# A change to a kernel

A Trainium2 kernel in raw Bass. Each change is traced through the code before it is run; then its result is given, and at the end why.

## The inputs

From the reference program:

~~~python
kernel_name = 'mk_vit_tower_d1_tok_img768_r4_97742f'
~~~

The reference program's inputs, by name, type and shape:

~~~text
x: float32 [64, 4, 137, 137]
L0_tok_W: float32 [192, 676]
L0_tok_b: float32 [192]
L0_tok_pos_emb: float32 [121, 192]
L0_attn_Wq: float32 [192, 192]
L0_attn_Wk: float32 [192, 192]
L0_attn_bk: float32 [192]
L0_attn_Wv: float32 [192, 192]
L0_attn_bv: float32 [192]
L0_attn_gq: float32 [192]
L0_attn_gk: float32 [192]
L0_attn_Wo: float32 [192, 192]
L0_attn_bo: float32 [192]
L0_ffn_Wr: float32 [8, 192]
L0_ffn_W1: float32 [8, 768, 192]
L0_ffn_b1: float32 [8, 768]
L0_ffn_W2: float32 [8, 192, 768]
L0_ffn_b2: float32 [8, 192]
L0_ffn_sW1: float32 [768, 192]
L0_ffn_sb1: float32 [768]
L0_ffn_sW2: float32 [192, 768]
L0_ffn_sb2: float32 [192]
~~~

## The kernel

This version passes the check below. Parts that the changes do not touch are left out, as marked.

~~~python
from contextlib import ExitStack
import concourse.bass as bass
from concourse import mybir
F32 = mybir.dt.float32
F32R = mybir.dt.float32r
U32 = mybir.dt.uint32
ALU = mybir.AluOpType
ACT = mybir.ActivationFunctionType
AX = mybir.AxisListType.X
P = 128
B = 64
N = 121
T = B * N
D = 192
DH = D // 2
NH = 12
HD = 16
NG = NH // 4
NE = 8
H = 768
MH = H // P
KE = 6
# ... lines 23 to 25 left out
GROUPS = 4
TS = GROUPS * P
CAP = T + TS
NSLOT = (2 * T + NE * (TS - 1)) // TS
NTHR = -(-T // TS)
SH = 16
SR = T // SH // GROUPS
# ... lines 33 to 36 left out
TAB = 16
C_ID = 0
C_TRI = C_ID + P
C_IOTA = C_TRI + P
C_CAP = C_IOTA + NE
# ... lines 42 to 44 left out
C_BIAS = C_LE + NE * NE
C_END = C_BIAS + 1
# ... lines 47 to 49 left out
        self.fixed = least is None
        self.least = 4 * (q if self.fixed else least) + off
        self.n = 4 * q + off
        self.m4, self.m2, self.pair = off % 4, off % 2, (off // 2) % 2
        self.quad = q + off // 4
        self.half = 2 * q + off // 2
    def valid(self):
        return not self.fixed or 0 <= self.n < B
    def since(self, k):
        assert self.fixed or self.least >= k
        return self.least >= k
class Slot:
    def __init__(self, q, off, least=None):
        self.fixed = least is None
        self.least = 2 * (q if self.fixed else least) + off
        self.n = 2 * q + off
        self.par = off % 2
        self.half = q + off // 2
        self.routed = self.least < NSLOT
        self.k = self.n - NSLOT
        self.khalf = self.half - NSLOT // 2
        self.wn = self.n if self.routed else NSLOT
        self.wpar = self.par if self.routed else 0
        self.whalf = self.half if self.routed else NSLOT // 2
        self.rows = P if self.routed else SE
        self.cols = GROUPS * self.rows
    def valid(self):
        return not self.fixed or 0 <= self.n < NALL
    def weights(self):
        return self.least <= NSLOT
    def since(self, k):
        assert self.fixed or self.least >= k or not self.routed or k > NSLOT
        return self.least >= k
    def tokens(self, rows):
        return rows[bass.ds(self.k * (SR * GROUPS), SR * GROUPS), :].rearrange("(p g) d -> p g d", g=GROUPS)
def build(nc, a):
    ctx = ExitStack()
    with ctx:
        def sb(name, shape, dt=F32, c=ctx):
            return c.enter_context(nc.sbuf_tensor(name, shape, dt))
        def sem(name):
            return ctx.enter_context(nc.semaphore(name))
        banks = [ctx.enter_context(nc.psum_tensor(f"bank{i}", [P, 512], F32)) for i in range(8)]
# ... lines 93 to 95 left out
        xs_rows = nc.dram_tensor("xs_rows", [NE * CAP, D], F32, kind="Internal").ap()
# ... lines 97 to 100 left out
        consts = sb("consts", [P, C_END])
# ... lines 102 to 107 left out
        zrow = sb("zrow", [1, NE], U32)
        w1raw = sb("w1raw", [P, W1C])
        w2raw = sb("w2raw", [P, W2C])
        b1 = sb("b1", [P, 2, MH])
# ... lines 112 to 115 left out
        hf = sb("hf", [P, 2, TS])
        ysb = sb("ysb", [P, 2, GROUPS, D])
        ztile = sb("ztile", [P, GROUPS * D])
# ... lines 119 to 123 left out
        step8 = sb("step8", [P, NE])
# ... lines 125 to 155 left out
        qT = sb("qT", [P, 2, NG, N], F32, one)
        kT = sb("kT", [P, 2, NG, N], F32, one)
        vsb = sb("vsb", [N, 2, D], F32, one)
        vn = sb("vn", [N, 2, NH, 32], F32, one)
        negmax = sb("negmax", [N, 2, NH], F32, one)
        rowsum = sb("rowsum", [N, 2, NH], F32, one)
        rinv = sb("rinv", [N, 2, NH], F32, one)
        probs = sb("probs", [N, 2, NH, N], F32, one)
# ... lines 164 to 180 left out
        hh = sb("hh", [P, 2, MH, TS], F32R)
        hl = sb("hl", [P, 2, MH, TS], F32R)
        acc = sb("acc", [SR, 2, GROUPS, D])
        ye = sb("ye", [SR, 2, 2, GROUPS, D])
        mrow = sb("mrow", [SR, 2, GROUPS, 4])
        gidx = sb("gidx", [SR, 2, GROUPS, 2], U32)
        behind = sb("behind", [SR, GROUPS, 2, NE - 1])
        moved = sb("moved", [SR, GROUPS, 2])
        gate = sb("gate", [SR, 2, 5, GROUPS])
        ld_w = sem("ld_w")
        ld_x = [sem(f"ld_x{i}") for i in range(2)]
        st_h2 = [sem(f"st_h2{i}") for i in range(2)]
        st_xf = [sem(f"st_xf{i}") for i in range(4)]
        st_meta = [sem(f"st_meta{i}") for i in range(2)]
        scat = [sem(f"scat{i}") for i in range(4)]
        ps_emb, ps_q, ps_k, ps_av, ps_qk, ps_v, ps_sc, ps_xfT, ps_xlnT, ps_wo, ps_lg, ps_pre = (
            sem(n) for n in ("ps_emb", "ps_q", "ps_k", "ps_av", "ps_qk", "ps_v", "ps_sc", "ps_xfT",
                             "ps_xlnT", "ps_wo", "ps_lg", "ps_pre"))
        sb_q, sb_k, sb_v, sb_oT, sb_xfT, sb_xlnT, exps = (
            sem(n) for n in ("sb_q", "sb_k", "sb_v", "sb_oT", "sb_xfT", "sb_xlnT", "exps"))
        d_ln1, d_qk, d_max, d_v, d_ln2, d_lg, d_route = (
            sem(n) for n in ("d_ln1", "d_qk", "d_max", "d_v", "d_ln2", "d_lg", "d_route"))
        p_rs1, p_rsq, p_rs2, p_hx = (sem(n) for n in ("p_rs1", "p_rsq", "p_rs2", "p_hx"))
        dve_passed, pool_passed = sem("dve_passed"), sem("pool_passed")
# ... lines 205 to 212 stand in the diff
        d_idx, a_gate, d_gate, d_acc = (sem(n) for n in ("d_idx", "a_gate", "d_gate", "d_acc"))
        LN1, QKN, LN2, ROUTE = 5, 7, 5, 15
        def phase1_over(eng):
            for i in range(4):
                eng.wait_ge(scat[i], 32 * B // 4)
                eng.wait_ge(st_xf[i], 16 * B // 4)
            for i in range(2):
                eng.wait_ge(st_h2[i], 16 * B // 2)
                eng.wait_ge(st_meta[i], 16 * B // 4)
            eng.wait_ge(exps, NH * B)
            eng.wait_ge(sb_xfT, B)
            eng.wait_ge(ps_cnt, 1)
            eng.wait_ge(d_route, ROUTE * B // 2)
            eng.wait_ge(p_rs2, B)
        def slots(eng, step):
# ... lines 228 to 231 left out
            def loop(q0, q1):
                with eng.Fori(q0, q1) as q:
                    for u in range(2):
                        step(lambda d, q=q, u=u: Slot(q, u + d, q0))
            straight(-2, 1)
            loop(1, NSLOT // 2 - 2)
            straight(NSLOT // 2 - 2, NSLOT // 2 + 1)
            loop(NSLOT // 2 + 1, NALL // 2 - 2)
            straight(NALL // 2 - 2, NALL // 2)
        def phase2_sp(sp):
            sp.wait_ge(d_tab, TAB)
            sp.wait_ge(init_p, 7)
            for i in range(4):
                sp.wait_ge(scat[i], 32 * B // 4)
            for e in range(NE):
                row = sp.value_load(zrow[0:1, e:e + 1], min_val=0, max_val=NE * CAP - TS)
                sp.dma_start(xs_rows[bass.ds(row, TS), :].rearrange("(p g) d -> p (g d)", g=GROUPS), ztile[:])\
                    .then_inc(st_zero, 16)
            sp.wait_ge(st_zero, 16 * NE)
            for i in range(4):
                sp.wait_ge(st_xf[i], 16 * B // 4)
            for i in range(2):
                sp.wait_ge(st_h2[i], 16 * B // 2)
                sp.wait_ge(st_meta[i], 16 * B // 4)
            phase1_over(sp)
            def entry(c, s, most):
                return sp.value_load(table[0:1, c, bass.ds(s.n, 1)], min_val=0, max_val=most)
            def of_expert(s, of):
                return of[bass.ds(entry(1, s, NE - 1), 1)] if s.routed else of[NE:NE + 1]
            def step(at):
                s = at(3)
                if s.valid():
                    if s.routed:
                        src = xs_rows[bass.ds(entry(0, s, NE * CAP - TS), TS), :]
                    if s.since(2):
                        sp.wait_ge(d_xs, 2 * (s.n - 2) + 2)
                    if s.routed:
                        sp.dma_start(xr[:, s.par], src.rearrange("(p g) d -> p g d", g=GROUPS))\
                            .then_inc(ld_xr[s.par], 16)
                    else:
                        sp.dma_start(xr[0:SR, s.par], s.tokens(xf_rows)).then_inc(ld_xr[s.par], 16)
                if s.valid() and s.weights():
                    of = of_expert(s, a["w1"])
                    if s.since(1):
                        sp.wait_ge(w1_lo, 2 * s.n)
                    sp.dma_start(w1raw[:], of.rearrange("e p c -> p (e c)")).then_inc(ld_w1, 16)
                if s.valid() and not s.routed:
                    if s.since(NSLOT + 2):
                        sp.wait_ge(d_idx, 5 * (s.k - 2) + 5)
                    sp.dma_start(mrow[:, s.par], s.tokens(meta_rows)).then_inc(ld_meta[s.par], 16)
                s = at(2)
                if s.valid() and s.weights():
                    of = of_expert(s, a["w2"])
                    if s.since(1):
                        sp.wait_ge(w2_hi, 2 * s.n)
                        sp.wait_ge(w2_lo, 2 * s.n)
                    sp.dma_start(w2raw[:], of.rearrange("e p c -> p (e c)")).then_inc(ld_w2, 16)
                s = at(3)
# ... lines 290 to 296 stand in the diff
                if s.valid() and s.routed:
                    dst = y_rows[bass.ds(s.n * TS, TS), :]
                    sp.wait_ge(d_y, 2 * GROUPS * (s.n + 1))
                    sp.dma_start(dst.rearrange("(p g) d -> p g d", g=GROUPS), ysb[:, s.par]).then_inc(st_y[s.par], 16)
                elif s.valid():
                    sp.wait_ge(d_out, 2 * s.k + 2)
                    sp.dma_start(s.tokens(a["out"]), ysb[0:SR, s.par]).then_inc(st_y[s.par], 16)
                s = at(2)
                if s.valid() and s.weights():
                    of = of_expert(s, a["b2"])
                    if s.since(2):
                        sp.wait_ge(d_y, 2 * GROUPS * (s.n - 1))
                    sp.dma_start(b2[:, s.par], of.rearrange("e p c -> p (e c)"))\
                        .then_inc(ld_b2[s.par], 16)
                if s.valid() and not s.routed:
                    if s.since(NSLOT + 2):
                        sp.wait_ge(d_out, 2 * (s.k - 2) + 2)
                    sp.dma_start(acc[:, s.par], s.tokens(h2_rows)).then_inc(ld_h2[s.par], 16)
            slots(sp, step)
            for i in range(2):
                sp.wait_ge(st_y[i], 16 * NALL // 2)
        def phase2_pe(pe):
            pe.wait_ge(d_route, ROUTE * B // 2)
            pe.wait_ge(sb_xlnT, B)
            pe.matmul(cnt_ps, ones[0:N, :], cmask[:, 0, 0], start=True, stop=True).then_inc(ps_cnt, 1)
            phase1_over(pe)
            pe.wait_ge(init_v, 4)
            def step(at):
                s = at(1)
                if s.valid():
                    pe.wait_ge(sb_T, 3 * s.n + 3)
                    pe.wait_ge(w1_hi, 3 * s.wn + 3)
# ... lines 329 to 343 stand in the diff
                            pe.wait_ge(sb_T, 3 * (s.n - 1) + c + 1)
                        for g in range(GROUPS):
                            mm = pe.transpose(banks[5 + c][:, g * s.rows:(g + 1) * s.rows].bitcast(F32R),
                                              xsplit[0:s.rows, g, c * P:(c + 1) * P], identr[0:s.rows, 0:s.rows])
# ... lines 348 to 357 stand in the diff
                            pe.wait_ge(d_y, 2 * GROUPS * (s.n - 1) + 2 * (g + GROUPS - 1))
                        out = banks[3 + g % 2][0:s.rows]
                        def high(k):
                            return pe.matmul(out[:, 0:2 * D], hh[:, s.par, k, g * s.rows:(g + 1) * s.rows],
                                             w2s[:, s.wpar, k].rearrange("p j d -> p (j d)"),
                                             start=k == 0, stop=k == MH - 1)
                        high(0)
                        for k in range(MH):
                            pe.matmul(out[:, 0:D], hl[:, s.par, k, g * s.rows:(g + 1) * s.rows],
                                      w2s[:, s.wpar, k, 0], start=False, stop=False)
# ... lines 368 to 373 stand in the diff
            def step(at):
                def w1_high(n):
                    s = at(2)
                    if s.valid() and s.weights():
                        if n == 0:
                            act.wait_ge(ld_w1, 16 * s.n + 16)
                            if s.since(2):
                                act.wait_ge(ps_h, MH * (s.n - 2) + MH)
                                act.wait_ge(w1_lo, 2 * (s.n - 2) + 2)
                        act.activation(w1h[:, s.par, n * H:(n + 1) * H], w1raw[:, n * H:(n + 1) * H], ACT.Copy)\
                            .then_inc(w1_hi, 1)
                def w2_high(n):
                    s = at(1)
                    if s.valid() and s.weights():
                        if n == 0:
                            act.wait_ge(ld_w2, 16 * s.n + 16)
                            if s.since(2):
                                act.wait_ge(ps_y, GROUPS * (s.n - 1))
                                act.wait_ge(w2_lo, 2 * (s.n - 2) + 2)
                        ks = slice(n * MH // 2, (n + 1) * MH // 2)
                        act.activation(w2s[:, s.par, ks, 0], w2raw[:].rearrange("p (k d) -> p k d", k=MH)[:, ks],
                                       ACT.Copy).then_inc(w2_hi, 1)
                def relu(m):
                    s = at(1)
# ... lines 398 to 416 stand in the diff
                        act.wait_ge(ps_T, 3 * s.n + c + 1)
# ... lines 418 to 426 stand in the diff
            def step(at):
                def low(s, done, high, highs, raw, hi, lo):
                    for i in range(2):
                        pool.wait_ge(high, highs * s.n + (highs if i else 1))
                        pool.tensor_tensor(lo[i], raw[i], hi[i].bitcast(F32), ALU.subtract).then_inc(done, 1)
                s = at(2)
                if s.valid() and s.weights():
                    if s.since(2):
                        pool.wait_ge(ps_h, MH * (s.n - 2) + MH)
                    cuts = [slice(i * H, (i + 1) * H) for i in range(2)]
                    low(s, w1_lo, w1_hi, 3, [w1raw[:, c] for c in cuts], [w1h[:, s.par, c] for c in cuts],
                        [w1l[:, s.par, c] for c in cuts])
                s = at(1)
                if s.valid() and s.weights():
                    if s.since(2):
                        pool.wait_ge(ps_y, GROUPS * (s.n - 1))
                    cuts = [slice(i * MH // 2, (i + 1) * MH // 2) for i in range(2)]
                    raw = w2raw[:].rearrange("p (k d) -> p k d", k=MH)
# ... lines 445 to 447 left out
                if s.valid() and not s.routed:
                    if not s.since(NSLOT + 1):
                        for i in range(2):
                            pool.wait_ge(st_y[i], 16 * NSLOT // 2)
                    pool.wait_ge(d_idx, 5 * s.k + 4)
                    if s.since(NSLOT + 2):
                        pool.wait_ge(d_acc, 8 * (s.k - 2) + 8)
                    pool.sem_inc(pool_passed, 1)
                    for k in range(2):
                        for g in range(GROUPS):
# ... lines 458 to 464 stand in the diff
            done = [0]
            def chain(ins):
                ins.then_inc(d_tab, 1)
                done[0] += 1
                dve.wait_ge(d_tab, done[0])
            slot_no = consts[0:1, C_SLOT:C_SLOT + NSLOT]
            dve.wait_ge(ps_cnt, 1)
            chain(dve.tensor_copy(cnt[:], cnt_ps))
            chain(dve.tensor_tensor(zrow[:], cnt[0:1, :], consts[0:1, C_CAP:C_CAP + NE], ALU.add))
            chain(dve.tensor_tensor(tcmp[:], cnt[:].unsqueeze(2).broadcast_to([P, NE, NTHR]),
                                    consts[:, C_THR:C_THR + NTHR].unsqueeze(1).broadcast_to([P, NE, NTHR]), ALU.is_gt))
            chain(dve.tensor_reduce(nsl[:], tcmp[:], AX, ALU.add))
            chain(dve.tensor_tensor(tcum[:], consts[0:1, C_LE:C_BIAS].rearrange("p (e f) -> p e f", e=NE),
                                    nsl[0:1].unsqueeze(1).broadcast_to([1, NE, NE]), ALU.mult))
            chain(dve.tensor_reduce(cum[:], tcum[:], AX, ALU.add))
            chain(dve.tensor_scalar(step8[:], nsl[:], -float(TS), float(CAP), ALU.mult, ALU.add))
            chain(dve.tensor_tensor(past[:], slot_no.unsqueeze(2).broadcast_to([1, NSLOT, NE]),
                                    cum[:].unsqueeze(1).broadcast_to([1, NSLOT, NE]), ALU.is_ge))
            chain(dve.tensor_tensor(tmul[:], past[:], step8[0:1].unsqueeze(1).broadcast_to([1, NSLOT, NE]), ALU.mult))
            chain(dve.tensor_reduce(tsum[:, 0], tmul[:, :, 0:NE - 1], AX, ALU.add))
            chain(dve.scalar_tensor_tensor(out=tsum[:, 1], in0=slot_no, scalar=float(TS), in1=tsum[:, 0],
                                           op0=ALU.mult, op1=ALU.add))
            chain(dve.tensor_scalar(tsum[:, 2], past[:, :, NE - 1], -1.0, 1.0, ALU.mult, ALU.add))
            chain(dve.tensor_tensor(tsum[:, 3], tsum[:, 1], tsum[:, 2], ALU.mult))
            chain(dve.tensor_reduce(tsum[:, 4], past[:, :, 0:NE - 1], AX, ALU.add))
            chain(dve.tensor_copy(table[:, 0], tsum[:, 3]))
            chain(dve.tensor_copy(table[:, 1], tsum[:, 4]))
            assert done[0] == TAB
            phase1_over(dve)
            def step(at):
# ... lines 495 to 512 stand in the diff
                    dve.tensor_copy(xsplit[:, :, 0:D], xr[:, s.par]).then_inc(d_xs, 1)
# ... lines 514 to 562 stand in the diff
                    if s.since(2):
                        dve.wait_ge(st_y[s.par], 16 * s.half)
# ... lines 565 to 574 stand in the diff
                        dve.wait_ge(d_y, 2 * GROUPS * s.n + 4 * (j + 1))
                        y = ysb[0:SR, s.par, 2 * j:2 * j + 2]
                        dve.scalar_tensor_tensor(out=y, in0=y, scalar=MOE_SCALE, in1=acc[:, s.par, 2 * j:2 * j + 2],
                                                 op0=ALU.mult, op1=ALU.add).then_inc(d_out, 1)
            slots(dve, step)
        block = ctx.enter_context(nc.Block())
        def quads(eng, step):
            for q in (-1, 0, 1):
                for u in range(4):
                    if 4 * q + u >= -4:
                        step(lambda d, q=q, u=u: Image(q, u + d), u)
            with eng.Fori(2, 15) as q:
# ... lines 587 to 593 left out
        def _(sp):
            for to, of in ((we, a["we"]), (wqkv, a["wqkv"]), (wo, a["wo"]), (wr, a["wr"]), (gains, a["gains"]),
                           (posb, a["posb"]), (consts, a["consts"])):
                sp.dma_start(to[:], of).then_inc(ld_w, 16)
            def step(at, u):
# ... lines 599 to 605 left out
                if b.valid():
                    sp.wait_ge(d_ln2, LN2 * b.n + 1)
                    sp.dma_start(h2_rows[bass.ds(b.n * N, N), :], h2[:, b.m2]).then_inc(st_h2[b.m2], 16)
                    sp.wait_ge(d_ln2, LN2 * b.n + LN2)
                    sp.dma_start(xf_rows[bass.ds(b.n * N, N), :], xf[:, b.m4]).then_inc(st_xf[b.m4], 16)
                b = at(-4)
                if b.valid() and u % 2 == 0:
                    sp.wait_ge(d_route, ROUTE * b.half + ROUTE)
                    sp.dma_start(meta_rows[bass.ds(b.n * N, 2 * N), :].rearrange("(j p) c -> p j c", j=2),
                                 meta[:, b.pair]).then_inc(st_meta[b.pair], 16)
# ... lines 616 to 618 left out
        def _(pe):
# ... lines 620 to 626 left out
            pe.wait_ge(init_p, 7)
            def step(at, u):
                b = at(0)
                if b.valid():
                    pe.wait_ge(d_qk, QKN * b.n + QKN)
                    transposes(banks[4], qpad[:, b.m2].rearrange("p h c -> p (h c)"), P, NG).then_inc(ps_q, 1)
                    pe.wait_ge(sb_v, b.n + 1)
                    transposes(banks[5], kpad[:, b.m2].rearrange("p h c -> p (h c)"), P, NG).then_inc(ps_k, 1)
                b = at(-2)
                if b.valid():
                    pe.wait_ge(sb_oT, b.n + 1)
                    if b.since(1):
                        pe.wait_ge(d_lg, b.n)
                    for t in range(NG):
                        mm = pe.matmul(wo_ps, oT[:, b.m2, t, :], wo[:, t, :], start=t == 0, stop=t == NG - 1)
                    mm.then_inc(ps_wo, 1)
                b = at(1)
# ... lines 644 to 662 stand in the diff
                        pe.wait_ge(d_ln2, LN2 * at(-2).n + 1)
                    else:
                        pe.wait_ge(d_lg, B)
                    pe.wait_ge(d_route, ROUTE * b.half + 10)
                    pe.matmul(pre_ps, ones[0:N, 0:N], cmask[:, b.pair].rearrange("p j e -> p (j e)"), start=True, stop=False)
# ... lines 668 to 670 left out
                if b.valid():
                    pe.wait_ge(sb_xlnT, b.n + 1)
                    if b.since(1):
                        pe.wait_ge(sb_q, NG * b.n)
                    for t in range(2):
                        mm = pe.matmul(banks[4][0:N, 0:2 * D], xlnT[:, b.m2, t, :], wqkv[:, t, 0:2 * D],
                                       start=t == 0, stop=t == 1)
                    mm.then_inc(ps_qk, 1)
                    if b.since(1):
                        pe.wait_ge(sb_k, b.n)
                    for t in range(2):
                        mm = pe.matmul(v_ps, xlnT[:, b.m2, t, :], wqkv[:, t, 2 * D:3 * D],
                                       start=t == 0, stop=t == 1)
                    mm.then_inc(ps_v, 1)
                b = at(-2)
                if b.valid():
# ... lines 687 to 689 left out
                    transposes(banks[6], xf[:, b.m4], DH, 2).then_inc(ps_xfT, 1)
                b = at(-1)
                if b.valid():
                    pe.wait_ge(d_v, 2 * b.n + 2)
                    if at(0).valid():
                        pe.wait_ge(exps, NH * (b.n + 1) + NG)
                    else:
                        pe.wait_ge(exps, NH * b.n + NH)
                        pe.wait_ge(sb_oT, b.n)
                    for hd in range(NH):
                        r, t = hd % 4, hd // 4
                        mm = pe.matmul(banks[0][32 * r:32 * (r + 1), t * N:(t + 1) * N], vn[:, b.m2, hd, :],
                                       probs[:, b.m2, hd, :], start=True, stop=True)
                    mm.then_inc(ps_av, 1)
                b = at(2)
                if b.valid():
# ... lines 706 to 708 left out
                    for k in range(KE):
                        mm = pe.matmul(emb_ps, xin[:, b.m2, k, :], we[:, k, :], start=k == 0, stop=k == KE - 1)
                    mm.then_inc(ps_emb, 1)
                b = at(-2)
                if b.valid():
                    pe.wait_ge(sb_xfT, b.n + 1)
                    for t in range(2):
                        mm = pe.matmul(lg_ps, xfT[:, b.m2, t, :], wr[:, t, :], start=t == 0, stop=t == 1)
                    mm.then_inc(ps_lg, 1)
# ... lines 718 to 720 left out
        def _(act):
# ... lines 722 to 724 left out
            act.wait_ge(init_p, 7)
            def step(at, u):
                b = at(0)
                if b.valid():
                    act.wait_ge(ps_q, b.n + 1)
                    if b.since(2):
                        act.wait_ge(ps_sc, 4 * (b.n - 2) + 4)
                    for t in range(NG):
                        act.activation(qT[:, b.m2, t, :], banks[4][:, t * N:(t + 1) * N], ACT.Copy,
# ... lines 734 to 757 stand in the diff
                    if b.since(2):
                        act.wait_ge(d_v, 2 * (b.n - 2) + 2)
                    copy(vsb[:, b.m2], v_ps).then_inc(sb_v, 1)
                b = at(-2)
                if b.valid():
# ... lines 763 to 765 left out
                    copy(xfT[:, b.m2].rearrange("p t n -> p (t n)"), banks[6][0:DH, 0:2 * N]).then_inc(sb_xfT, 1)
                b = at(-1)
                if b.valid():
                    act.wait_ge(ps_av, b.n + 1)
                    if b.since(2):
                        act.wait_ge(ps_wo, b.n - 1)
                    act.activation(oT[:, b.m2].rearrange("p t n -> p (t n)"), banks[0][:, 0:NG * N], ACT.Identity,
                                   bias=consts[:, C_BIAS:C_BIAS + 1]).then_inc(sb_oT, 1)
# ... lines 774 to 776 left out
        def _(pool):
            pool.memset(ones[:], 1.0).then_inc(init_p, 1)
            pool.memset(qpad[:], 0.0).then_inc(init_p, 1)
            pool.memset(kpad[:], 0.0).then_inc(init_p, 1)
            pool.wait_ge(init_p, 3)
            pool.memset(xlnT[DH:DH + 1], 1.0).then_inc(init_p, 1)
            pool.wait_ge(init_p, 4)
            pool.memset(vn[:], 0.0).then_inc(init_p, 1)
            pool.wait_ge(init_p, 5)
            pool.memset(mhalf[:], -0.5).then_inc(init_p, 1)
            pool.memset(ztile[:], 0.0).then_inc(init_p, 1)
            pool.wait_ge(init_p, 7)
# ... lines 789 to 821 left out
        def _(dve):
# ... lines 823 to 829 left out
            def step(at, u):
# ... lines 831 to 916 left out
                def top_two(part):
# ... lines 918 to 920 left out
                    pp, base = b.pair, ROUTE * b.half
# ... lines 922 to 953 left out
                def rows(part):
                    b = at(-4)
                    if not b.valid() or u % 2:
                        return
                    pp, base = b.pair, ROUTE * b.half
                    if part == 0:
                        dve.wait_ge(ps_pre, b.half + 1)
                        dve.tensor_tensor(place[:, pp], pre_ps.rearrange("p (j e) -> p j e", j=2),
                                          consts[0:N, C_CAP:C_CAP + NE].unsqueeze(1).broadcast_to([N, 2, NE]),
                                          ALU.add).then_inc(d_route, 1)
                    elif part == 1:
                        dve.wait_ge(d_route, base + 11)
                        for j in range(2):
                            dve.tensor_tensor(picked[:, pp, j], hot[:, pp, j],
                                              place[:, pp, j].unsqueeze(1).broadcast_to([N, 2, NE]), ALU.mult)\
                                .then_inc(d_route, 1)
                    elif part == 2:
                        dve.wait_ge(d_route, base + 13)
                        if b.since(4):
                            dve.wait_ge(st_meta[pp], 16 * b.quad)
                            dve.wait_ge(scat[b.m4], 32 * b.quad)
                            dve.wait_ge(scat[b.m4 + 1], 32 * b.quad)
                        dve.tensor_reduce(meta[:, pp, :, 2:4], picked[:, pp], AX, ALU.add).then_inc(d_route, 1)
                    else:
                        dve.wait_ge(d_route, base + 14)
                        dve.tensor_copy(dest[:, pp], meta[:, pp, :, 2:4]).then_inc(d_route, 1)
# ... lines 980 to 1030 left out
def kernel(**inputs):
# ... lines 1032 to 1057 left out
    w1 = np.concatenate([f("L0_ffn_W1"), f("L0_ffn_sW1")[None]]).transpose(0, 2, 1)
    w1 = np.stack([w1[:, 0:P], np.concatenate([w1[:, P:D], w1[:, 0:2 * P - D]], axis=1), w1[:, 2 * P - D:D]], axis=2)
    w2 = np.concatenate([f("L0_ffn_W2"), f("L0_ffn_sW2")[None]]).transpose(0, 2, 1)
    w2 = w2.reshape(NE + 1, MH, P, D).transpose(0, 2, 1, 3)
    b1 = np.concatenate([f("L0_ffn_b1"), f("L0_ffn_sb1")[None]]).reshape(NE + 1, MH, P).transpose(0, 2, 1)
    b2 = np.concatenate([f("L0_ffn_b2"), f("L0_ffn_sb2")[None]])
    b2 = np.broadcast_to(b2[:, None], (NE + 1, P, D))
    consts = np.zeros((P, C_END), np.float32)
# ... lines 1066 to 1072 left out
    consts[HD, C_BIAS] = 1
# ... lines 1074 to 1083 left out
~~~

## The check

Each version is built for the chip and then run in the instruction-level simulator with its race detector on. The run must end, and the outputs must be finite and agree with the reference within bounds. A version can fail by a data race, a semaphore race, a deadlock, NaN or inf, wrong values, a read of memory that it has not written, or a refusal by the build. The simulator fills memory that was never written with NaN and refuses most reads of bytes that still belong to an earlier tile.

## Change 1, to the kernel above

~~~diff
--- before.py
+++ after.py
@@ -205,8 +205,9 @@
         init_v, init_p = sem("init_v"), sem("init_p")
         ps_cnt, d_tab, st_zero = sem("ps_cnt"), sem("d_tab"), sem("st_zero")
         ld_w1, ld_w2 = sem("ld_w1"), sem("ld_w2")
-        ld_b1, ld_b2, ld_xr, ld_meta, ld_h2, st_y, gath = (
-            [sem(f"{n}{i}") for i in range(2)] for n in ("ld_b1", "ld_b2", "ld_xr", "ld_meta", "ld_h2", "st_y", "gath"))
+        ld_b1, ld_b2, ld_xr, ld_meta, ld_h2, st_y = (
+            [sem(f"{n}{i}") for i in range(2)] for n in ("ld_b1", "ld_b2", "ld_xr", "ld_meta", "ld_h2", "st_y"))
+        gath = [[sem(f"gath{i}{k}") for k in range(2)] for i in range(2)]
         w1_hi, w1_lo, w2_hi, w2_lo = (sem(n) for n in ("w1_hi", "w1_lo", "w2_hi", "w2_lo"))
         d_xs, ps_T, sb_T, ps_h, sb_h, d_h, ps_y, d_y, d_out = (
             sem(n) for n in ("d_xs", "ps_T", "sb_T", "ps_h", "sb_h", "d_h", "ps_y", "d_y", "d_out"))
@@ -290,7 +291,7 @@
                 if s.valid() and s.weights():
                     of = of_expert(s, a["b1"])
                     if s.since(2):
-                        sp.wait_ge(sb_h, MH * (s.n - 2) + MH)
+                        sp.wait_ge(sb_h, 2 * MH * (s.n - 1))
                     sp.dma_start(b1[:, s.par], of.rearrange("e p c -> p (e c)"))\
                         .then_inc(ld_b1[s.par], 16)
                 s = at(0)
@@ -329,15 +330,17 @@
                     pe.wait_ge(w1_lo, 2 * s.wn + 2)
                     for m in range(MH):
                         if m >= 3:
-                            pe.wait_ge(sb_h, MH * s.n + m - 2)
+                            pe.wait_ge(sb_h, 2 * (MH * s.n + m - 2))
                         elif s.since(1):
-                            pe.wait_ge(sb_h, MH * (s.n - 1) + m + 4)
+                            pe.wait_ge(sb_h, 2 * (MH * (s.n - 1) + m + 4))
                         for n, (wt, c) in enumerate(((w1h, 2), (w1h, 1), (w1h, 0), (w1l, 1), (w1l, 0))):
                             mm = pe.matmul(banks[m % 3][:, 0:s.cols], wt[:, s.wpar, c * H + m * P:c * H + (m + 1) * P],
                                            xT[:, s.par, c, 0:s.cols], start=n == 0, stop=n == 4)
                         mm.then_inc(ps_h, 1)
-                s = at(2)
-                if s.valid():
+                def transposed():
+                    s = at(2)
+                    if not s.valid():
+                        return
                     pe.wait_ge(d_xs, 2 * s.n + 2)
                     for c in range(3):
                         if s.since(1):
@@ -348,10 +351,12 @@
                         mm.then_inc(ps_T, 1)
                 s = at(0)
                 if s.valid():
-                    pe.wait_ge(d_h, 2 * MH * s.n + 2 * MH)
+                    pe.wait_ge(d_h, MH * s.n + MH)
                     pe.wait_ge(w2_hi, 2 * s.wn + 2)
                     pe.wait_ge(w2_lo, 2 * s.wn + 2)
                     for g in range(GROUPS):
+                        if g == GROUPS - 1:
+                            transposed()
                         if g >= 2:
                             pe.wait_ge(d_y, 2 * GROUPS * s.n + 2 * (g - 1))
                         elif s.since(1):
@@ -368,6 +373,8 @@
                         for k in range(1, MH):
                             mm = high(k)
                         mm.then_inc(ps_y, 1)
+                else:
+                    transposed()
             slots(pe, step)
         def phase2_act(act):
             phase1_over(act)
@@ -398,19 +405,26 @@
                     if s.valid():
                         if m == 0:
                             act.wait_ge(ld_b1[s.wpar], 16 * s.whalf + 16)
+                            if s.since(2):
+                                act.wait_ge(ps_y, GROUPS * (s.n - 1))
                         act.wait_ge(ps_h, MH * s.n + m + 1)
                         if m >= 2:
-                            act.wait_ge(d_h, 2 * (MH * s.n + m - 2) + 2)
+                            act.wait_ge(d_h, MH * s.n + m - 1)
                         elif s.since(1):
-                            act.wait_ge(d_h, 2 * (MH * (s.n - 1) + m + 4) + 2)
-                        act.activation(hf[:, m % 2, 0:s.cols], banks[m % 3][:, 0:s.cols], ACT.Relu,
-                                       bias=b1[:, s.wpar, m:m + 1]).then_inc(sb_h, 1)
+                            act.wait_ge(d_h, MH * (s.n - 1) + m + 5)
+                        for to in (hf[:, m % 2], hh[:, s.par, m]):
+                            act.activation(to[:, 0:s.cols], banks[m % 3][:, 0:s.cols], ACT.Relu,
+                                           bias=b1[:, s.wpar, m:m + 1]).then_inc(sb_h, 1)
+                s = at(1)
+                if s.valid() and not s.routed:
+                    act.wait_ge(d_idx, 5 * s.k + 5)
+                    act.activation(gate[:, s.par, 1], gate[:, s.par, 0], ACT.Exp).then_inc(a_gate, 1)
                 for m in range(MH):
                     relu(m)
-                    if m < 3:
-                        w1_high(m)
-                    elif m < 5:
-                        w2_high(m - 3)
+                for n in range(3):
+                    w1_high(n)
+                w2_high(0)
+                w2_high(1)
                 s = at(2)
                 if s.valid():
                     for c in range(3):
@@ -418,9 +432,6 @@
                         if c == 0 and s.since(2):
                             act.wait_ge(ps_h, MH * (s.n - 2) + MH)
                         act.activation(xT[:, s.par, c, 0:s.cols], banks[5 + c][:, 0:s.cols], ACT.Copy).then_inc(sb_T, 1)
-                if s.valid() and not s.routed:
-                    act.wait_ge(d_idx, 5 * s.k + 5)
-                    act.activation(gate[:, s.par, 1], gate[:, s.par, 0], ACT.Exp).then_inc(a_gate, 1)
             slots(act, step)
         def phase2_pool(pool):
             phase1_over(pool)
@@ -458,7 +469,7 @@
                             pool.indirect_dma_start(
                                 out=ye[:, s.par, k, g], out_offset=None, in_=y_rows,
                                 in_offset=bass.IndirectOffsetOnAxis(ap=gidx[:, s.par, g, k:k + 1], axis=0))\
-                                .then_inc(gath[s.par], 16)
+                                .then_inc(gath[s.par][k], 16)
             slots(pool, step)
         def phase2_dve(dve):
             dve.tensor_copy(identr[:], ident).then_inc(init_v, 1)
@@ -495,18 +506,15 @@
                 def split_h(m):
                     s = at(1)
                     if s.valid():
-                        base = 2 * (MH * s.n + m)
                         if m == 0 and s.since(2):
                             dve.wait_ge(ps_y, GROUPS * (s.n - 1))
-                        dve.wait_ge(sb_h, MH * s.n + m + 1)
-                        dve.tensor_copy(hh[:, s.par, m, 0:s.cols], hf[:, m % 2, 0:s.cols]).then_inc(d_h, 1)
-                        dve.wait_ge(d_h, base + 1)
+                        dve.wait_ge(sb_h, 2 * (MH * s.n + m) + 2)
                         dve.tensor_tensor(hl[:, s.par, m, 0:s.cols], hf[:, m % 2, 0:s.cols],
                                           hh[:, s.par, m, 0:s.cols].bitcast(F32), ALU.subtract).then_inc(d_h, 1)
-                split_h(0)
-                split_h(1)
-                s = at(2)
-                if s.valid():
+                def split_x():
+                    s = at(2)
+                    if not s.valid():
+                        return
                     dve.wait_ge(ld_xr[s.par], 16 * s.half + 16)
                     if s.since(1):
                         dve.wait_ge(ps_T, 3 * (s.n - 1) + 3)
@@ -514,49 +522,63 @@
                     dve.wait_ge(d_xs, 2 * s.n + 1)
                     dve.tensor_tensor(xsplit[:, :, D:2 * D], xr[:, s.par], xsplit[:, :, 0:D].bitcast(F32),
                                       ALU.subtract).then_inc(d_xs, 1)
-                for m in range(2, MH):
-                    split_h(m)
-                s = at(1)
-                if s.valid() and not s.routed:
-                    base = 3 * s.k
-                    dve.wait_ge(a_gate, s.k + 1)
-                    dve.tensor_scalar(gate[:, s.par, 2], gate[:, s.par, 1], 1.0, None, ALU.add).then_inc(d_gate, 1)
-                    dve.wait_ge(d_gate, base + 1)
-                    dve.reciprocal(gate[:, s.par, 3], gate[:, s.par, 2]).then_inc(d_gate, 1)
-                    dve.wait_ge(d_gate, base + 2)
-                    dve.tensor_tensor(gate[:, s.par, 4], gate[:, s.par, 1], gate[:, s.par, 3], ALU.mult)\
-                        .then_inc(d_gate, 1)
-                s = at(0)
-                if s.valid() and not s.routed:
-                    base = 8 * s.k
-                    dve.wait_ge(d_gate, 3 * s.k + 3)
-                    dve.wait_ge(ld_h2[s.par], 16 * s.khalf + 16)
-                    dve.wait_ge(gath[s.par], 128 * s.khalf + 128)
-                    for k in range(2):
-                        for g in range(GROUPS):
-                            if k:
-                                dve.wait_ge(d_acc, base + g + 1)
-                            dve.scalar_tensor_tensor(out=acc[:, s.par, g], in0=ye[:, s.par, k, g],
-                                                     scalar=gate[:, s.par, 3 + k, g:g + 1], in1=acc[:, s.par, g],
-                                                     op0=ALU.mult, op1=ALU.add).then_inc(d_acc, 1)
-                s = at(2)
-                if s.valid() and not s.routed:
-                    dve.wait_ge(ld_meta[s.par], 16 * s.khalf + 16)
+                def accumulate(k):
+                    s = at(0)
+                    if not s.valid() or s.routed:
+                        return
+                    if k == 0:
+                        dve.wait_ge(d_gate, 3 * s.k + 3)
+                        dve.wait_ge(ld_h2[s.par], 16 * s.khalf + 16)
+                    dve.wait_ge(gath[s.par][k], 16 * GROUPS * (s.khalf + 1))
+                    for g in range(GROUPS):
+                        if k:
+                            dve.wait_ge(d_acc, 8 * s.k + g + 1)
+                        dve.scalar_tensor_tensor(out=acc[:, s.par, g], in0=ye[:, s.par, k, g],
+                                                 scalar=gate[:, s.par, 3 + k, g:g + 1], in1=acc[:, s.par, g],
+                                                 op0=ALU.mult, op1=ALU.add).then_inc(d_acc, 1)
+                def rows(part):
+                    s = at(2)
+                    if not s.valid() or s.routed:
+                        return
                     base, regions = 5 * s.k, NE - 1
                     shape = [SR, GROUPS, 2, regions]
-                    dve.tensor_tensor(behind[:], mrow[:, s.par, :, 2:4].unsqueeze(3).broadcast_to(shape),
-                                      consts[0:SR, C_CAP + 1:C_CAP + NE].unsqueeze(1).unsqueeze(1).broadcast_to(shape),
-                                      ALU.is_ge).then_inc(d_idx, 1)
-                    dve.wait_ge(d_idx, base + 1)
-                    dve.tensor_tensor(behind[:], behind[:],
-                                      step8[0:SR, 0:regions].unsqueeze(1).unsqueeze(1).broadcast_to(shape),
-                                      ALU.mult).then_inc(d_idx, 1)
-                    dve.wait_ge(d_idx, base + 2)
-                    dve.tensor_reduce(moved[:], behind[:], AX, ALU.add).then_inc(d_idx, 1)
-                    dve.wait_ge(d_idx, base + 3)
-                    dve.tensor_tensor(gidx[:, s.par], mrow[:, s.par, :, 2:4], moved[:], ALU.subtract).then_inc(d_idx, 1)
-                    dve.tensor_tensor(gate[:, s.par, 0], mrow[:, s.par, :, 1], mrow[:, s.par, :, 0],
-                                      ALU.subtract).then_inc(d_idx, 1)
+                    if part == 0:
+                        dve.wait_ge(ld_meta[s.par], 16 * s.khalf + 16)
+                        dve.tensor_tensor(behind[:], mrow[:, s.par, :, 2:4].unsqueeze(3).broadcast_to(shape),
+                                          consts[0:SR, C_CAP + 1:C_CAP + NE].unsqueeze(1).unsqueeze(1)
+                                          .broadcast_to(shape), ALU.is_ge).then_inc(d_idx, 1)
+                    elif part == 1:
+                        dve.wait_ge(d_idx, base + 1)
+                        dve.tensor_tensor(behind[:], behind[:],
+                                          step8[0:SR, 0:regions].unsqueeze(1).unsqueeze(1).broadcast_to(shape),
+                                          ALU.mult).then_inc(d_idx, 1)
+                    elif part == 2:
+                        dve.wait_ge(d_idx, base + 2)
+                        dve.tensor_reduce(moved[:], behind[:], AX, ALU.add).then_inc(d_idx, 1)
+                    elif part == 3:
+                        dve.wait_ge(d_idx, base + 3)
+                        dve.tensor_tensor(gidx[:, s.par], mrow[:, s.par, :, 2:4], moved[:], ALU.subtract)\
+                            .then_inc(d_idx, 1)
+                        dve.tensor_tensor(gate[:, s.par, 0], mrow[:, s.par, :, 1], mrow[:, s.par, :, 0],
+                                          ALU.subtract).then_inc(d_idx, 1)
+                def gates(part):
+                    s = at(1)
+                    if not s.valid() or s.routed:
+                        return
+                    if part == 0:
+                        dve.wait_ge(a_gate, s.k + 1)
+                        dve.tensor_scalar(gate[:, s.par, 2], gate[:, s.par, 1], 1.0, None, ALU.add).then_inc(d_gate, 1)
+                    elif part == 1:
+                        dve.wait_ge(d_gate, 3 * s.k + 1)
+                        dve.reciprocal(gate[:, s.par, 3], gate[:, s.par, 2]).then_inc(d_gate, 1)
+                    elif part == 2:
+                        dve.wait_ge(d_gate, 3 * s.k + 2)
+                        dve.tensor_tensor(gate[:, s.par, 4], gate[:, s.par, 1], gate[:, s.par, 3], ALU.mult)\
+                            .then_inc(d_gate, 1)
+                for m in range(MH):
+                    split_h(m)
+                    rows(m)
+                    gates(m)
                 s = at(0)
                 if s.valid():
                     dve.wait_ge(ld_b2[s.wpar], 16 * s.whalf + 16)
@@ -565,10 +587,16 @@
                     r = P if s.routed else SR
                     for g in range(GROUPS):
                         y, base = ysb[0:r, s.par, g], 2 * (GROUPS * s.n + g)
+                        if g == 1:
+                            split_x()
+                        elif g % 2 == 0:
+                            accumulate(g // 2)
                         dve.wait_ge(ps_y, GROUPS * s.n + g + 1)
                         dve.tensor_tensor(y, banks[3 + g % 2][0:r, D:2 * D], b2[0:r, s.wpar], ALU.add).then_inc(d_y, 1)
                         dve.wait_ge(d_y, base + 1)
                         dve.tensor_tensor(y, banks[3 + g % 2][0:r, 0:D], y, ALU.add).then_inc(d_y, 1)
+                else:
+                    split_x()
                 if s.valid() and not s.routed:
                     dve.wait_ge(d_acc, 8 * s.k + 8)
                     for j in range(2):
@@ -644,19 +672,23 @@
                 if b.valid():
                     pe.wait_ge(d_ln1, LN1 * b.n + LN1)
                     transposes(banks[7], xln[:, b.m2], DH, 2).then_inc(ps_xlnT, 1)
-                b = at(0)
-                if b.valid():
-                    pe.wait_ge(sb_q, NG * b.n + NG)
-                    pe.wait_ge(sb_k, b.n + 1)
-                    if b.since(2):
-                        pe.wait_ge(sb_oT, b.n - 1)
-                    for r in range(4):
-                        if b.since(1):
-                            pe.wait_ge(exps, NH * (b.n - 1) + NG * (r + 1))
-                        for t in range(NG):
-                            mm = pe.matmul(banks[r][0:N, t * N:(t + 1) * N], kT[32 * r:32 * r + HD, b.m2, t, :],
-                                           qT[32 * r:32 * r + HD, b.m2, t, :], start=True, stop=True)
-                        mm.then_inc(ps_sc, 1)
+                def scores(r):
+                    b = at(0)
+                    if not b.valid():
+                        return
+                    if r == 0:
+                        pe.wait_ge(sb_q, NG * b.n + NG)
+                        pe.wait_ge(sb_k, b.n + 1)
+                        if b.since(2):
+                            pe.wait_ge(sb_oT, b.n - 1)
+                    if b.since(1):
+                        pe.wait_ge(exps, NH * (b.n - 1) + NG * (r + 1))
+                    for t in range(NG):
+                        mm = pe.matmul(banks[r][0:N, t * N:(t + 1) * N], kT[32 * r:32 * r + HD, b.m2, t, :],
+                                       qT[32 * r:32 * r + HD, b.m2, t, :], start=True, stop=True)
+                    mm.then_inc(ps_sc, 1)
+                for r in range(4):
+                    scores(r)
                 b = at(-4)
                 if b.valid() and u % 2 == 0:
                     if at(-2).valid():
@@ -734,24 +766,27 @@
                                        scale=gain[:, t:t + 1]).then_inc(sb_q, 1)
                     act.wait_ge(ps_k, b.n + 1)
                     copy(kT[:, b.m2].rearrange("p t n -> p (t n)"), banks[5][:, 0:NG * N]).then_inc(sb_k, 1)
+                def exp(r):
+                    b = at(0)
+                    if not b.valid():
+                        return
+                    act.wait_ge(d_max, 4 * b.n + r + 1)
+                    if r == 0 and b.since(2):
+                        act.wait_ge(ps_av, b.n - 1)
+                        act.wait_ge(d_v, 2 * (b.n - 2) + 1)
+                    for t in range(NG):
+                        hd = 4 * t + r
+                        act.activation(probs[:, b.m2, hd, :], banks[r][0:N, t * N:(t + 1) * N], ACT.Exp,
+                                       bias=negmax[:, b.m2, hd:hd + 1], accum_out=rowsum[:, b.m2, hd:hd + 1])\
+                            .then_inc(exps, 1)
                 b = at(1)
                 if b.valid():
                     act.wait_ge(ps_xlnT, b.n + 1)
                     if b.since(2):
                         act.wait_ge(ps_v, b.n - 1)
                     copy(xlnT[0:DH, b.m2].rearrange("p t n -> p (t n)"), banks[7][0:DH, 0:2 * N]).then_inc(sb_xlnT, 1)
-                b = at(0)
-                if b.valid():
-                    for r in range(4):
-                        act.wait_ge(d_max, 4 * b.n + r + 1)
-                        if r == 0 and b.since(2):
-                            act.wait_ge(ps_av, b.n - 1)
-                            act.wait_ge(d_v, 2 * (b.n - 2) + 1)
-                        for t in range(NG):
-                            hd = 4 * t + r
-                            act.activation(probs[:, b.m2, hd, :], banks[r][0:N, t * N:(t + 1) * N], ACT.Exp,
-                                           bias=negmax[:, b.m2, hd:hd + 1], accum_out=rowsum[:, b.m2, hd:hd + 1])\
-                                .then_inc(exps, 1)
+                for r in range(4):
+                    exp(r)
                 b = at(1)
                 if b.valid():
                     act.wait_ge(ps_v, b.n + 1)
~~~

### Trace

**Step 1. The hunks in order.**
- Semaphores: `gath` goes from one semaphore per parity to `gath[i][k]`, one per parity and k.
- SP: the `b1` wait on `sb_h` becomes `2 * MH * (s.n - 1)`.
- PE: the `sb_h` waits double. The at(2) transposes (`xsplit` to banks 5..7) move into `transposed()`, called before y group 3, or in the `else`. The `d_h` wait becomes `MH * s.n + MH`.
- ACT: relu writes `hf` and `hh`, each incrementing `sb_h`, with a new `ps_y` wait. The gate Exp moves to at(1) at the head of the step. The w1/w2 high copies follow all relus.
- Pool: gathers increment `gath[s.par][k]`.
- DVE: the `hh` copy is gone. `split_x` moves to y group 1 and `accumulate(k)` to groups 0 and 2. `rows(part)` and `gates(part)` run inside the m loop, touching `behind`, `moved`, `gidx` and `gate`.
- Phase 1: `scores(r)` and `exp(r)` become functions called in the same place.

**Step 2. sb_h and d_h counts.** With MH=6, relu m of slot n brings `sb_h` to 2(6n+m)+2.
- DVE waits exactly that. For n=0, m=0 it is 2, after both `hf` and `hh` are written.
- PE at m=3, n=0 waits 2(0+1)=2, so bank 0 has been read by both activations. At m=0, n=1 it waits 2(0+4)=8, which is relu 3 of slot 0, the last user of bank 0.
- SP waits 12(n-1), all of slot n-2, before overwriting `b1` of that parity.

ACT reuses `hf[m%2]` at m=2, n=0 after `d_h` 1. At n=1, m=0 it waits 5, which covers chunk 4. At n=1, m=1 it waits 6, covering chunk 5. These close.

**Step 3. Does ACT overwrite `hh` while PE reads it?** The same parity was last used by slot n-2. `act.wait_ge(ps_y, GROUPS * (s.n - 1))` demands all four groups of slot n-2. For n=2 that is 4, reached in an earlier PE step. PE sees ACT's `hh` through `d_h`, because DVE incremented it after waiting for both activations. An F32R output from ACT already exists in `w1h`.

**Step 4. Can the moved transposes block?** In a middle step with at(0)=10, PE issues h of slot 11, then y groups 0..2 of slot 10, and then waits `d_xs` 26 for slot 12. DVE runs `split_x` for slot 12 before its wait for y group 1, needing `ld_xr` of slot 12 and `ps_T` of slot 11. Both belong to the preceding step. PE group 2 needs DVE group 0 only; group 3 needs group 1, which follows `split_x`. In the first steps at(0) is invalid and both engines take their `else`. In the last ones at(2) is invalid and both return. There is no cycle here.

The local `s`, `g` and `c` in `transposed()` do not disturb the outer `g` that `high` uses.

**Step 5. ACT order.** The w1 high copies of at(2) come after the relus of at(1), which need PE's h of at(1). Its weights were prepared one step earlier. SP waits for those copies and then continues with loads wanted in the following step. The gate Exp of at(1) waits `d_idx` 5k+5, raised by `rows(3)` in the preceding DVE step, and `gates(0)` then finds `a_gate`. No circular wait appears.

**Step 6. Gather counts.** NSLOT=(15488+4088)//512=38, which is even, so parity and `khalf` agree. Each `gath[par][k]` receives four increments of 16 per shared slot. The first wait is 64 and the next on that parity is 128. The next gather on a parity waits for `d_acc` of k-2, so a later gather cannot fill an earlier wait. `acc` and `ye` reads stay guarded, and `d_acc` 8k+g+1 orders the second accumulate after the first.

**Step 7. Which waits left with the moved index block?** In the old DVE step the at(0) accumulation came first:
`dve.wait_ge(gath[s.par], 128 * s.khalf + 128)`,
and the at(2) index block ran after it. Slots at(0) and at(2) share a parity. That wait therefore also proved that the gathers reading `gidx[:, par]` for at(0) had ended before at(2) rewrote the buffer.

Now `rows(m)` runs in the m loop, ahead of `accumulate(0)` and `accumulate(1)`. Does something else order the write?

**Step 8. Follow gidx with numbers.** The step with at(0)=38 has at(2)=40, so k=2, parity 0. DVE's `rows(3)` executes `dve.tensor_tensor(gidx[:, s.par], ...)` on `gidx[:, 0]`. Its preceding waits are:
- `ld_meta[0]` at 16*1+16=32
- `d_idx` 11, 12 and 13
- the `sb_h` waits of slot 39

SP's load of that meta waits only for `d_idx` 5, which is DVE's own work for slot 38. ACT and PE progress in slot 39 does not depend on the gathers.

The readers of `gidx[:, 0]` are the eight gathers of slot 38 (`ap=gidx[:, s.par, g, k:k + 1]`). By the printed lines Pool issues them only after `st_y[i]` reaches 16*19 on both parities, including the store of slot 37. DVE does not wait for that store on its path to `rows(3)`: its `st_y` wait for slot 38 stands later, in the y part, and names parity 0, not slot 37's parity 1.

So those gathers may be in flight, or not yet issued, when slot 40's indices replace slot 38's. DVE's first `gath` wait for slot 38 is in `accumulate(0)`, after the write.

**Step 9. Could a hidden order exist?** `pool_passed` is incremented before the gathers start, so even a wait on it would not prove their reads ended. The DVE step is visible from `split_h` to `d_out` and has no such wait. Lines 445 to 447 are left out and may re-select `s`; whichever slot they select, DVE has no completion wait for slot 38's gathers before slot 40's `rows(3)`. The Trainium skill's DMA page offers only the full completion count as proof that a DMA is done; issue order gives none.

A middle trip shows the same: slot 46's indices overwrite slot 44's with only `gath` for slot 43 passed. The last is slot 53 over slot 51.

**Step 10. Other buffers in the moved blocks.** `gate[:, par, 0]` of at(0) was read by ACT before `a_gate`, on which DVE waited one step earlier. `gate[3]` and `gate[4]` written by `gates` belong to at(1), the other parity. `mrow` reload waits for `d_idx`. `behind` and `moved` are protected by the preceding `d_idx` waits. Only `gidx` lost its guard.

**Step 11. Phase 1.** `scores(0..3)` and `exp(0..3)` run in the same order with the same waits and values as the loops did, so nothing changes.

**Step 12. Weighing.** The handshake counts hold and no deadlock is seen. The write of `gidx[:, par]` for slot n against the gathers of slot n-2 is unordered in every shared trip from k=2. If the indices were replaced early, wrong rows would follow, but the unordered access is met first. The forecast is a data race on `gidx` between the Vector write and Pool's indirect DMA.

Verdict before the run: it fails with a data race (chance of passing: 5 in 100).

### Result

The version failed with a data race.

~~~text
RaceCondition: Single-core race (core 0)
WRITE(gidx) without proper synchronization with prior op READ(gidx) that updates gath00 to 16, but this WRITE only waited on gath00 >= 0.
Prior Instruction I-6694 :  PL DMACopy out=[dt.float32@ye_set:[[3072, 121], [1, 192]]] in=[dt.float32@y_rows_set:[[192, 19456], [1, 192]], dt.uint32@gidx_set:[[16, 121], [1, 1]], R[Pool_last_index_6692]] queue=qPoolDynamic mode=Copy oob_is_err=True cce_op=AluOpType.bypass single_packet=False ant_dge_precooked=False  update:S[gath00]+=16
Current Instruction I-8968 : DVE TensorTensor wait:S[d_idx]>=13 out=[dt.uint32@gidx_set:[[16, 121], [1, 8]]] in=[dt.float32@mrow_set+2:[[32, 121], [4, 4], [1, 2]], dt.float32@moved_set:[[8, 121], [1, 8]]] op=AluOpType.subtract  update:S[d_idx]++1
~~~

## Trying a fix

Steps 7 and 8 found this fault: DVE's `gidx` write I-8968, waiting `d_idx` 13, is slot 40's; gather I-6694 raised `gath00` to 16, slot 38's first. The repair needs both k semaphores' full counts for slot n-2 before that write, once `s.since(NSLOT + 2)`.

~~~diff
--- before.py
+++ after.py
@@ -558,4 +558,7 @@
                     elif part == 3:
                         dve.wait_ge(d_idx, base + 3)
+                        if s.since(NSLOT + 2):
+                            for k in range(2):
+                                dve.wait_ge(gath[s.par][k], 16 * GROUPS * s.khalf)
                         dve.tensor_tensor(gidx[:, s.par], mrow[:, s.par, :, 2:4], moved[:], ALU.subtract)\
                             .then_inc(d_idx, 1)
~~~

For slot 40 `khalf` is 1, so both waits ask 64, the four gathers of slot 38 on each k; later slots follow per parity. Slot 40's gathers wait for the new indices, so they cannot fill the count early. The new risk is deadlock, but slot 38's gathers need slot 37's store and its own `d_idx`, both from earlier DVE steps. A second race hidden by the first remains possible; the `gate`, `hh` and `acc` handshakes recount well. Chance of passing: 88 in 100.

The patched version passed the check.

The run confirms that the added waits end the reported race and that no deadlock or second race shows; the patched version was not run on a chip. It cures the fault. It gives up the overlap of slot n-2's gathers with the `gidx` and `gate` writes of `rows(3)` and the `split_h(4)` and `split_h(5)` behind them. For the k=1 gathers it also gives up the overlap with `accumulate(0)`, y groups 0 and 1 and `split_x`. The `gidx` write could instead follow `accumulate(1)`, by which point both `gath` waits have passed. The forecast's freedom from deadlock rests partly on Pool's left-out lines.

## Why change 1 failed

The rule comes from the Trainium skill's DMA page: only a DMA's full completion count shows that it is done. It follows that a gather's index reads are done by then too. Before the change, `dve.wait_ge(gath[s.par], 128 * s.khalf + 128)` stood ahead of the index block and covered all eight gathers.

A chip could be harmed too (not run): before slot 40's `gidx` write DVE does not wait for the `st_y` counts that Pool awaits, so slot 38's gathers may still be unissued and would then fetch slot 40's rows.

The trace in hindsight. The forecast was right. Steps 7 and 8 decided it, by finding the lost `gath` wait and naming slot 38 against slot 40. Step 8's list of the waits before `rows(3)` is incomplete: `split_h(0)` also waits on `ps_y`, and `gates(0)` to `gates(2)` wait on `a_gate` and `d_gate`. None of these waits follows the gathers. The recounts agree: NSLOT = 19576 // 512 = 38, `ld_meta[0]` 32, `d_idx` 11, 12 and 13, and a first `gath` wait of 64. Step 9 noted left-out Pool lines for the slot that issues the gathers, but its argument holds whichever slot they select; the result settles that no hidden order covers the pair. Its last trip, "slot 53 over slot 51", rests on `NALL`, whose definition is left out. That step's middle trip was not reported by any run, but the wait in the patched version covers it by the same formula.

To carry over. When a block that rewrites memory that a DMA reads, such as a gather's indices, is moved earlier in an engine's step, check whether a completion wait it used to follow was also the only proof that the earlier DMAs had read that memory.
